# A change to a kernel

A Trainium2 kernel in raw Bass. Each change is traced through the code before it is run; then its result is given, and at the end why.

## The inputs

The reference program's inputs, by name, type and shape:

~~~text
x: float32 [32, 128, 128]
ctx_1024: float32 [32, 128, 128]
L0_attn_W_in: float32 [128, 642]
L0_attn_conv_w: float32 [4, 1, 384]
L0_attn_conv_b: float32 [384]
L0_attn_dt_bias: float32 [2]
L0_attn_A_log: float32 [2]
L0_attn_D: float32 [2]
L0_attn_norm_scale: float32 [256]
L0_attn_W_out: float32 [256, 128]
L0_xattn_wq: float32 [128, 128]
L0_xattn_wk: float32 [128, 128]
L0_xattn_wv: float32 [128, 128]
L0_xattn_wo: float32 [128, 128]
L0_ffn_router_w: float32 [8, 128]
L0_ffn_gate_w: float32 [8, 512, 128]
L0_ffn_up_w: float32 [8, 512, 128]
L0_ffn_down_w: float32 [8, 128, 512]
~~~

## The kernel

This version passes the check below. Parts that the changes do not touch are left out, as marked.

~~~python
from contextlib import ExitStack
import concourse.bass as bass
from concourse import mybir
F32 = mybir.dt.float32
F32R = mybir.dt.float32r
BF16 = mybir.dt.bfloat16
I32 = mybir.dt.int32
ALU = mybir.AluOpType
ACT = mybir.ActivationFunctionType
AX_X = mybir.AxisListType.X
P = 128
EPS = 1e-5
NEG = -30000.0
def build(nc, t, out):
    NB, S, D = t["x"].shape
# ... lines 16 to 19 left out
    NPAIR = NB // 2
# ... lines 21 to 26 left out
    with ExitStack() as ctx:
# ... lines 28 to 30 left out
        def sem(name):
            return ctx.enter_context(nc.semaphore(name))
        def sem2(name):
            return [sem(name + "0"), sem(name + "1")]
        bank = [ctx.enter_context(nc.psum_tensor(f"bank{i}", [P, 512], F32)) for i in range(8)]
# ... lines 36 to 51 left out
        after = sb("after", [P, P])
# ... lines 53 to 120 left out
        NE = t["L0_ffn_gate_w"].shape[0]
        F = t["L0_ffn_gate_w"].shape[1]
        FC = F // P
        TOPK = 2
        TOKENS = NB * S
        NTILE = TOKENS * TOPK // P + NE
# ... lines 127 to 133 left out
        before = sb("before", [P, P], BF16)
# ... lines 135 to 140 left out
        tile_no = sb("tile_no", [1, NTILE])
# ... lines 142 to 159 left out
        passed = sb("passed", [1, NTILE, NE - 1])
        passed_c = sb("passed_c", [1, NTILE, NE - 1])
        tile_e = sb("tile_e", [1, NTILE])
        tile_r = sb("tile_r", [1, NTILE])
        tile_v = sb("tile_v", [1, NTILE])
        tile_col = sb("tile_col", [1, NTILE], I32)
        tile_row = sb("tile_row", [1, NTILE], I32)
        pad_at = sb("pad_at", [1, NE], I32)
        wg = [sb(f"wg{i}", [P, NE * F], F32R) for i in range(2)]
        wu = [sb(f"wu{i}", [P, NE * F], F32R) for i in range(2)]
        wd = sb("wd", [P, NE * F])
# ... lines 171 to 174 left out
        sg = [sb(f"sg{q}", [P, F]) for q in range(2)]
        hid = [sb(f"hid{q}", [P, F]) for q in range(2)]
        hT = [sb(f"hT{q}", [P, F]) for q in range(2)]
# ... lines 178 to 202 left out
        s_dtx = sem("dt_exp")
        split_hi, split_lo = sem("split_hi"), sem("split_lo")
        bc_ps, z_ps, x_ps = sem("bc_ps"), sem("z_ps"), sem2("x_ps")
        t_bc_r, z_ev, t_x_r = sem("t_bc_r"), sem("z_ev"), sem2("t_x_r")
        bc_gated, x_gated, xdt_r = sem("bc_gated"), sem2("x_gated"), sem2("xdt_r")
        ua_r, sg_ps, e_r = sem2("ua_r"), sem2("sg_ps"), sem2("e_r")
        w_raw, w_r = sem2("w_raw"), sem2("w_r")
        y_ps, y_r, sq_r = sem2("y_ps"), sem2("y_r"), sem2("sq_r")
        o_ps, o_ev = sem2("o_ps"), sem2("o_ev")
        s_out = sem("out_written")
        rg_r = sem("rg_r")
        ln_x, ln_s, ln_v, ln_r, ln_d = sem("ln_x"), sem("ln_s"), sem("ln_v"), sem("ln_r"), sem("ln_done")
        ln_e = sem("ln_e")
        s_wx = sem("attn_weights_loaded")
        s_wT = sem("attn_weights_T")
        s_wTr = sem("attn_weights_T_ready")
        s_wop = sem("wo_pad_written")
        a_ld = sem2("a_loaded")
        tr_ps, aT_r, qk_ps, qa_r, q_st, v_ps, v_r = (sem(n) for n in ("tr_ps", "aT_r", "qk_ps", "qa_r", "q_split", "v_ps", "v_r"))
        scr_w, st_ld = sem2("scratch_written"), sem2("stack_loaded")
        s_ps, red = sem2("s_ps"), sem("red")
        nm_s, nmT_ps, nmT_r = sem("nm_split"), sem("nmT_ps"), sem("nmT_r")
        t_ps, p_r, pv_ps, att_r = sem("t_ps"), sem("p_r"), sem("pv_ps"), sem("att_r")
        z2_ps, lnz, inv_r, an_r, o2_ps, o2_r = (sem(n) for n in ("z2_ps", "lnz", "inv_r", "an_r", "o2_ps", "o2_r"))
        spare_w = sem("spare_written")
        early_done = sem("early_phases_done")
        c3, rw_ld, rw_t, rw_r = sem("consts3"), sem("rw_loaded"), sem("rw_turned"), sem("rw_ready")
        pad_w, pad_d = sem("pad_row_written"), sem("pad_rows_placed")
        row_c, r_tr, r_T, r_lg = sem("row_copied"), sem("r_tr"), sem("r_T"), sem("r_logits")
# ... lines 232 to 238 stand in the diff
        p_sc = sem2("parts_scattered")
        f_ld = sem2("f_loaded")
        f_c, f_v, f_rr, f_bb, f_n, f_w = sem("f_chain"), sem("f_v"), sem("f_rr"), sem("f_bb"), sem("f_n"), sem2("f_written")
        block = ctx.enter_context(nc.Block())
        def hand_over(eng):
            eng.drain().then_inc(early_done, 1)
            eng.wait_ge(early_done, 5)
        NW = 9
        def wait(eng, s, v):
            if not isinstance(v, int) or v > 0:
                eng.wait_ge(s, v)
        def wait_apart(eng, s, v, written=0):
            eng.wait_ge(s, v)
            if eng is nc.gpsimd:
                wait(eng, spare_w, written)
                nc.gpsimd.tensor_tensor(spare_pool[:, :], minus_half[0:1, 0:1], minus_half[0:1, 0:1], ALU.add).then_inc(spare_w, 1)
# ... lines 255 to 261 stand in the diff
            body(NPAIR - 1, 1, False, False, NPAIR // 2 - 1)
        @block.sync
        def _(sp):
            for g in range(2):
                sp.dma_start(x_nat[:, 4 * g:4 * g + 4, :], x_rows[:, 4 * g:4 * g + 4, :]).then_inc(s_xl[g], 16)
            sp.dma_start(w_in[:, :], t["L0_attn_W_in"]).then_inc(s_win, 16)
            sp.dma_start(cw[:, :, :].rearrange("p k c -> p (k c)"),
                         t["L0_attn_conv_w"].rearrange("k a c -> a (k c)").to_broadcast([P, TAPS * CC])).then_inc(s_w, 16)
            sp.dma_start(cb[:, :], t["L0_attn_conv_b"][None, :].to_broadcast([3, CC])).then_inc(s_w, 16)
            sp.dma_start(w_out[:, :, :], t["L0_attn_W_out"].rearrange("(h p) e -> p h e", p=P)).then_inc(s_w, 16)
            with nc.allow_non_contiguous_dma(reason="256 scales, once"):
                sp.dma_start(nscale[:, :], t["L0_attn_norm_scale"].rearrange("(h p) -> p h", p=P)).then_inc(s_w, 16)
            for dst, name in ((a_log, "A_log"), (dt_bias, "dt_bias"), (d_skip, "D")):
                sp.dma_start(dst[:, :], t["L0_attn_" + name][None, :].to_broadcast([P, NH])).then_inc(s_w, 16)
            for g in range(2, NB // 4):
                sp.dma_start(x_nat[:, 4 * g:4 * g + 4, :], x_rows[:, 4 * g:4 * g + 4, :]).then_inc(s_xl[g], 16)
            for k in ("wq", "wk", "wv", "wo"):
                sp.dma_start(wx_nat[k][:, :], t["L0_xattn_" + k]).then_inc(s_wx, 16)
            sp.wait_ge(s_wTr, 4)
            for h in range(HEADS):
                g, q = divmod(h, HG)
                sp.dma_start(wo_pad[32 * q:32 * q + HD, g, :], wx_T["wo"][HD * h:HD * h + HD, :]).then_inc(s_wop, 16)
            def load_a(n, p):
                sp.wait_ge(ln_d, n + 1)
                if not isinstance(n, int) or n >= 2:
                    sp.wait_ge(tr_ps, n - 1)
                sp.dma_start(a_in[p][:, 0, :, :], x_nat[:, bass.ds(n * 2, 2), :]).then_inc(a_ld[p], 16)
                sp.dma_start(a_in[p][:, 1, :, :], ctx_rows[:, bass.ds(n * 2, 2), :]).then_inc(a_ld[p], 16)
            def restack(n, p, k):
                sp.wait_ge(q_st, 3 * n + 3)
# ... lines 292 to 307 left out
            def body(n, p, nxt, nxt2, turn):
                if nxt:
                    restack(n + 1, 1 - p, turn + p)
                if nxt2:
                    load_a(n + 2, p)
            pairs(sp, body)
            sp.wait_ge(ln_d, 2 * NPAIR)
# ... lines 315 to 317 left out
            def load_w(k, e):
                if k < 2:
                    src = srcs[k][bass.ds(e, 1), :, :].rearrange("e (c f) d -> f (e c) d", c=FC)
                else:
                    src = srcs[k][bass.ds(e, 1), :, :].rearrange("e h (c f) -> h (e c) f", c=FC)
# ... lines 323 to 325 left out
            with sp.Fori(0, NE - 1) as e:
                for k in range(3):
                    sp.wait_ge(wn_tr, e * 3 + k + 1)
# ... lines 329 to 332 left out
            for k in range(2):
                sp.wait_ge(sc_d[k], 16 * 4 * NPAIR // 2)
            for e in range(NE):
                at = sp.value_load(pad_at[0:1, e:e + 1], min_val=e * CAP, max_val=e * CAP + TOKENS)
                sp.dma_start(slots[bass.ds(at, P), :], pad_rows[:, :]).then_inc(pad_w, 16)
            sp.wait_ge(pad_w, 16 * NE + 16)
            def load_tile(i, q):
                at = sp.value_load(tile_row[0:1, bass.ds(i, 1)], min_val=0, max_val=PAD_ROW)
                sp.dma_start(xs_in[q][:, :], slots[bass.ds(at, P), :]).then_inc(xs_ld[q], 16)
            load_tile(0, 0)
            load_tile(1, 1)
            with sp.Fori(0, NTILE // 2 - 1) as i:
# ... lines 345 to 347 left out
            for q in range(2):
                sp.wait_ge(p_sc[q], 16 * NTILE // 2)
            by_token = parts[0:TOKENS * TOPK, :].rearrange("(k m s) d -> s k m d", k=TOPK, s=S)
            def load_y(g, q):
                for k in range(TOPK):
                    sp.dma_start(y_in[q][:, k, :, :], by_token[:, k, bass.ds(g * 4, 4), :]).then_inc(f_ld[q], 16)
            def store(g, q):
                sp.wait_ge(f_n, g + 1)
                sp.dma_start(out_rows[:, bass.ds(g * 4, 4), :], f_o[q][:, :, :]).then_inc(f_w[q], 16)
            load_y(0, 0)
            load_y(1, 1)
            with sp.Fori(0, NG // 2 - 1) as i:
# ... lines 360 to 367 left out
        def _(pool):
# ... lines 369 to 404 left out
            def ua_step(n, j):
                wait(pool, sg_ps[j], n)
                nc.gpsimd.tensor_tensor(ua[j][:, :, :], upto[:, :, :],
                                        dt_a[:, bass.ds(n * 2 + j, 1), :].rearrange("p b h -> p (b h)")[:, :, None].to_broadcast([P, NH, S]),
# ... lines 409 to 425 left out
            def body(n, p, nxt, nxt2, turn):
                for j in range(2):
                    if nxt:
                        ua_step(n + 1, j)
                    skip_step(n, j)
                rms_step(n, p)
                ln_rstd(n, p, 0)
            pairs(pool, body)
            def body(n, p, nxt, nxt2, turn):
                ln_rstd(n, p, NPAIR)
            pairs(pool, body)
# ... lines 437 to 454 left out
            const3(nc.gpsimd.iota(tile_no[:, :], pattern=[[1, NTILE]], base=0, channel_multiplier=0, allow_small_or_imprecise_dtypes=True))
            const3(nc.gpsimd.memset(minus_half4[:, :], -0.5))
            assert made[0] == C3N
            def scatter(n, p, j, k):
# ... lines 459 to 461 left out
                nc.gpsimd.indirect_dma_start(out=slots, out_offset=bass.IndirectOffsetOnAxis(ap=slot_i[p][:, 2 * j + k:2 * j + k + 1], axis=0),
                                             in_=row[p][k][:, j, :], in_offset=None).then_inc(sc_d[p], 16)
            def body(n, p, nxt, nxt2, turn):
                for j in range(2):
                    for k in range(TOPK):
                        scatter(n, p, j, k)
            pairs(pool, body)
            with pool.Fori(0, NTILE // 2) as i:
                for q in range(2):
                    wait_apart(pool, m_y, i * 2 + q + 1, i * 2 + q + NPAIR)
                    nc.gpsimd.indirect_dma_start(out=parts, out_offset=bass.IndirectOffsetOnAxis(ap=part_i[q][:, 0:1], axis=0),
                                                 in_=y_out[q][:, :], in_offset=None).then_inc(p_sc[q], 16)
            with pool.Fori(0, NG // 2) as i:
# ... lines 475 to 484 left out
        def _(pe):
# ... lines 486 to 502 left out
            def front_bc(n, p):
                pe.wait_ge(split_lo, n + 1)
                wait(pe, bc_gated, n)
                o = bank[0][:, 0:2 * S]
                pe.matmul(o, cb_rows[:, DI:CC], half_ones[:, :], start=True, stop=False)
                for k in range(TAPS):
                    for wt, xx in ((wconv_h, xh), (wconv_h, xl), (wconv_l, xh)):
                        last = pe.matmul(o, wt[:, k, DI:CC], xx[p][:, :, k:k + S], start=False,
                                         stop=(k == TAPS - 1 and wt is wconv_l))
                last.then_inc(bc_ps, 1)
            def front_z(n, p):
                wait(pe, z_ev, n)
                for h in range(NH):
                    o = bank[1][:, h * 2 * S:(h + 1) * 2 * S]
                    for q, (wt, xx) in enumerate(((wz_h, xh), (wz_h, xl), (wz_l, xh))):
# ... lines 518 to 520 left out
            def front_x(n, p, j):
                wait(pe, x_gated[j], n)
                o = bank[2 + j][:, 0:DI]
                pe.matmul(o, half_ones[:, 0:P], cb_rows[:, 0:DI], start=True, stop=False)
                for k in range(TAPS):
                    for xx, wt in ((xh, wconv_h), (xl, wconv_h), (xh, wconv_l)):
                        last = pe.matmul(o, xx[p][:, j, k:k + S], wt[:, k, 0:DI], start=False,
                                         stop=(k == TAPS - 1 and wt is wconv_l))
                last.then_inc(x_ps[j], 1)
            def seg(n, p, j):
                pe.wait_ge(bc_gated, n + 1)
                pe.wait_ge(ua_r[j], n + 1)
                wait(pe, w_raw[j], n)
# ... lines 534 to 538 left out
            def yy(n, p, j):
                pe.wait_ge(w_r[j], n + 1)
                pe.wait_ge(xdt_r[j], n + 1)
                if j == 0:
                    wait(pe, y_r[1], n)
# ... lines 544 to 549 left out
            def oo(n, p, j):
                pe.wait_ge(sq_r[j], n + 1)
                if j == 0:
                    wait(pe, o_ev[1], n)
# ... lines 554 to 564 left out
            def body(n, p, nxt, nxt2, turn):
                seg(n, p, 0)
                if nxt:
                    front_bc(n + 1, 1 - p)
                seg(n, p, 1)
                if nxt:
                    front_z(n + 1, 1 - p)
                yy(n, p, 0)
                if nxt:
                    front_x(n + 1, 1 - p, 0)
                yy(n, p, 1)
                oo(n, p, 0)
                if nxt:
                    front_x(n + 1, 1 - p, 1)
                oo(n, p, 1)
            pairs(pe, body)
            pe.wait_ge(s_wx, 64)
            for k, name in enumerate(("wq", "wk", "wv", "wo")):
                last = pe.transpose(bank[0][:, k * P:(k + 1) * P], wx_nat[name][:, :], ident[:, :])
            last.then_inc(s_wT, 4)
            def front_tr(n, p, k):
                pe.wait_ge(a_ld[p], k * 32 + 32)
                wait(pe, v_r, n)
# ... lines 588 to 591 left out
            def front_qk(n, p):
                pe.wait_ge(aT_r, n + 1)
                wait(pe, q_st, 3 * n)
# ... lines 595 to 601 left out
            def scores(n, p, j, g, k):
                m = n * 2 + j
                if g == 0:
                    pe.wait_ge(st_ld[p], k * 96 + 96)
                    wait(pe, nmT_r, m)
                if g >= 2:
                    pe.wait_ge(red, m * 4 + g - 1)
                elif g == 1:
                    wait(pe, red, m * 4)
# ... lines 611 to 622 left out
            def scores_T(n, p, j, g):
# ... lines 624 to 628 left out
                else:
                    wait(pe, p_r, m * 4)
# ... lines 631 to 638 left out
            def values(n, p, j, g):
                m = n * 2 + j
                pe.wait_ge(p_r, m * 4 + g + 1)
                if g == 0:
                    pe.wait_ge(v_r, n + 1)
                    wait(pe, att_r, m)
# ... lines 645 to 649 left out
            def sums(n, j):
                m = n * 2 + j
                pe.wait_ge(att_r, m + 1)
                wait(pe, ln_x, (m + NPAIR * 2))
# ... lines 654 to 668 left out
            def body(n, p, nxt, nxt2, turn):
                if nxt:
                    front_tr(n + 1, 1 - p, turn + p)
                for g in range(HG):
                    scores_T(n, p, 0, g)
                    if g == 0 and nxt:
                        front_qk(n + 1, 1 - p)
                        front_v(n + 1, 1 - p)
                    scores(n, p, 1, g, turn)
                    if g:
                        values(n, p, 0, g - 1)
                values(n, p, 0, 3)
                turn_max(n, 1)
                sums(n, 0)
                for g in range(HG):
                    scores_T(n, p, 1, g)
                    if g == 1:
                        out_proj(n, 0)
                    if nxt:
                        scores(n + 1, 1 - p, 0, g, turn + p)
                    if g:
                        values(n, p, 1, g - 1)
                values(n, p, 1, 3)
                if nxt:
                    turn_max(n + 1, 0)
                sums(n, 1)
                out_proj(n, 1)
            pairs(pe, body)
            pe.wait_ge(ln_d, 2 * NPAIR)
            hand_over(pe)
            pe.wait_ge(rw_ld, 16)
            pe.transpose(bank[0][:, 0:NE], rw_nat[:, :], ident[0:NE, 0:NE]).then_inc(rw_t, 1)
# ... lines 701 to 707 stand in the diff
            pe.wait_ge(rw_r, 1)
            pe.wait_ge(c3, C3N)
            def body(n, p, nxt, nxt2, turn):
                pe.wait_ge(row_c, n + 1)
                for j in range(2):
                    last = pe.transpose(bank[4][:, j * P:(j + 1) * P], row[p][0][:, j, 0:D], ident[:, :])
                last.then_inc(r_tr, 1)
                pe.wait_ge(r_T, n + 1)
                for j in range(2):
                    last = pe.matmul(bank[5][:, j * NE:(j + 1) * NE], x2T[p][:, j * S:(j + 1) * S], rw_T[:, :], start=True, stop=True)
                last.then_inc(r_lg, 1)
                pe.wait_ge(rt, n * RT + 8)
                pe.matmul(bank[6][:, 0:NE], before[:, :], both[p][:, 0, :], start=True, stop=True)
                pe.matmul(bank[6][:, NE:2 * NE], before[:, :], both[p][:, 1, :], start=True, stop=False)
                pe.matmul(bank[6][:, NE:2 * NE], ones_b[:, :], both[p][:, 0, :], start=False, stop=True)
                pe.matmul(bank[6][:, 2 * NE:3 * NE], ones_b[:, :], both[p][:, 0, :], start=True, stop=False)
                pe.matmul(bank[6][:, 2 * NE:3 * NE], ones_b[:, :], both[p][:, 1, :], start=False, stop=True).then_inc(r_cnt, 1)
            pairs(pe, body)
            pe.wait_ge(tab, TABN)
            def turn_tile(i, q, turn):
                pe.wait_ge(xs_ld[q], turn * 16 + 16)
                wait(pe, m_lo, i)
                pe.transpose(bank[0][:, 0:P], xs_in[q][:, 0:D], ident[:, :]).then_inc(m_tr, 1)
            def gate_up(i, q):
                col = pe.value_load(tile_col[0:1, bass.ds(i, 1)], min_val=0, max_val=(NE - 1) * F)
                pe.wait_ge(m_lo, i + 1)
                for w, b, s_, free, in ((wg, bank[1], m_g, m_sg), (wu, bank[2], m_u, m_hid)):
                    wait(pe, free, i)
                    for z_, (xx, part) in enumerate(((xeh, 0), (xel, 0), (xeh, 1))):
                        last = pe.matmul(b[:, :], xx[q][:, :], w[part][:, bass.ds(col, F)], start=(z_ == 0), stop=(z_ == 2))
                    last.then_inc(s_, 1)
            def turn_hid(i, q):
                pe.wait_ge(m_hid, i + 1)
                wait(pe, m_hT, i)
                for c in range(FC):
                    last = pe.transpose(bank[3][:, c * P:(c + 1) * P], hid[q][:, c * P:(c + 1) * P], ident[:, :])
                last.then_inc(m_ht, 1)
            def down(i, q):
                col = pe.value_load(tile_col[0:1, bass.ds(i, 1)], min_val=0, max_val=(NE - 1) * F)
                pe.wait_ge(m_hT, i + 1)
                wait(pe, m_y, i)
                for c in range(FC):
                    last = pe.matmul(bank[4][:, 0:D], hT[q][:, c * P:(c + 1) * P], wd[:, bass.ds(col + c * P, P)],
                                     start=(c == 0), stop=(c == FC - 1))
# ... lines 752 to 758 stand in the diff
                body(NTILE - 1, 1, False, NTILE // 2 - 1)
            def first():
                turn_tile(0, 0, 0)
                gate_up(0, 0)
            def body(i, q, nxt, turn):
                if nxt:
                    turn_tile(i + 1, 1 - q, turn + q)
                turn_hid(i, q)
                if nxt:
                    gate_up(i + 1, 1 - q)
                down(i, q)
            tiles(pe, first, body)
        @block.scalar
        def _(act):
            nc.scalar.preload_act_table_set("natural_log_exp_and_others")
            for g in range(NB // 4):
                act.wait_ge(s_xtr, g + 1)
                nc.scalar.activation(xT[:, 4 * g:4 * g + 4, :], bank[g % 2][:, :].rearrange("p (b s) -> p b s", b=4),
                                     ACT.Copy).then_inc(s_xT, 1)
            act.wait_ge(s_w, 16 * 7)
            nc.scalar.activation(a_neg[:, :], a_log[:, :], ACT.Exp).then_inc(s_aprep, 1)
            act.wait_ge(s_dt, 1)
            nc.scalar.activation(dt_e[:, :, :], dt_v[:, :, :], ACT.Abs).then_inc(s_dtx, 1)
            act.wait_ge(s_dtx, 1)
            nc.scalar.activation(dt_e[:, :, :], dt_e[:, :, :], ACT.Exp, scale=-1.0).then_inc(s_dtx, 1)
            act.wait_ge(s_dtx, 2)
            nc.scalar.activation(dt_e[:, :, :], dt_e[:, :, :], ACT.Ln, bias=1.0).then_inc(s_dtx, 1)
            nc.scalar.preload_act_table_set("exp_and_others")
            def hi(n, p):
                if not isinstance(n, int) or n >= 2:
                    act.wait_ge(x_ps[1], n - 1)
                nc.scalar.activation(xh[p][:, :, TAPS - 1:TAPS - 1 + S], xT[:, bass.ds(n * 2, 2), :], ACT.Copy).then_inc(split_hi, 1)
# ... lines 791 to 793 left out
            def z_copy(n, p):
# ... lines 795 to 797 left out
                nc.scalar.activation(z_sb[p][:, :, :].rearrange("p h s -> p (h s)"), bank[1][:, :], ACT.Copy).then_inc(z_ev, 1)
# ... lines 799 to 801 left out
            def xdt_step(n, p, j):
# ... lines 803 to 805 left out
                for h in range(NH):
                    last = nc.scalar.activation(xdt[p][j][:, h * P:(h + 1) * P], x_s[j][:, h * P:(h + 1) * P], ACT.Copy,
                                                scale=dt_half[:, bass.ds(n * 2 + j, 1), h])
                last.then_inc(xdt_r[j], 1)
            def e_step(n, j):
                act.wait_ge(sg_ps[j], n + 1)
                wait(act, w_raw[j], n)
                nc.scalar.activation(e_sb[j][:, :, :].rearrange("p h s -> p (h s)"), bank[4 + j][:, S:S + NH * S],
                                     ACT.Exp).then_inc(e_r[j], 1)
            def sq_step(n, j):
                act.wait_ge(y_r[j], n + 1)
                wait(act, o_ps[j], n)
# ... lines 818 to 827 left out
            def body(n, p, nxt, nxt2, turn):
                e_step(n, 0)
                if nxt:
                    tanh_bc(n + 1)
                e_step(n, 1)
                if nxt:
                    z_copy(n + 1, 1 - p)
                sq_step(n, 0)
                if nxt:
                    tanh_x(n + 1, 0)
                    xdt_step(n + 1, 1 - p, 0)
                sq_step(n, 1)
                if nxt2:
                    hi(n + 2, p)
                if nxt:
                    tanh_x(n + 1, 1)
                    xdt_step(n + 1, 1 - p, 1)
            pairs(act, body)
            for k, name in enumerate(("wq", "wk", "wv", "wo")):
                act.wait_ge(s_wT, 4)
                nc.scalar.activation(wx_T[name][:, :], bank[0][:, k * P:(k + 1) * P], ACT.Copy).then_inc(s_wTr, 1)
            nc.scalar.preload_act_table_set("natural_log_exp_and_others")
            def copy_aT(n, p):
                act.wait_ge(tr_ps, n + 1)
                nc.scalar.activation(a_T[p][:, :, :].rearrange("p a s -> p (a s)"), bank[0][:, :], ACT.Copy).then_inc(aT_r, 1)
            def first_part(n, p, k):
# ... lines 854 to 856 left out
                nc.scalar.activation(qk_part[p][:, 0, :, :].rearrange("p a s -> p (a s)"), bank[1][:, :], ACT.Copy).then_inc(qa_r, 1)
            def copy_v(n, p):
                act.wait_ge(v_ps, n + 1)
                for j in range(2):
                    last = nc.scalar.activation(v_pad[p][j][:, :, 0:HD],
                                                bank[0][:, j * P:(j + 1) * P].rearrange("p (h d) -> p h d", d=HD), ACT.Copy)
# ... lines 863 to 867 left out
            def copy_att(n, j):
                m = n * 2 + j
                act.wait_ge(pv_ps, m + 1)
                nc.scalar.activation(att[j][:, :], bank[6][:, :], ACT.Copy).then_inc(att_r, 1)
            def invert(n, j):
                m = n * 2 + j
                act.wait_ge(z2_ps, m + 1)
                nc.scalar.activation(inv[j][:, :], bank[7][:, :], ACT.Ln).then_inc(lnz, 1)
                act.wait_ge(lnz, m + 1)
                nc.scalar.activation(inv[j][:, :], inv[j][:, :], ACT.Exp, scale=-1.0).then_inc(inv_r, 1)
            copy_aT(0, 0)
            first_part(0, 0, 0)
            copy_v(0, 0)
            def body(n, p, nxt, nxt2, turn):
                if nxt:
                    copy_aT(n + 1, 1 - p)
                for g in range(HG):
                    exps(n, 0, g)
                    if g == 0 and nxt:
                        first_part(n + 1, 1 - p, turn + p)
                if nxt:
                    copy_v(n + 1, 1 - p)
                copy_att(n, 0)
                invert(n, 0)
                for g in range(HG):
                    exps(n, 1, g)
                copy_att(n, 1)
                invert(n, 1)
            pairs(act, body)
# ... lines 897 to 906 stand in the diff
                    act.wait_ge(sc_d[p], turn * 64)
                for k in range(TOPK):
                    nc.scalar.activation(row[p][k][:, :, 0:D], x_nat[:, bass.ds(n * 2, 2), :], ACT.Copy)
                    last = nc.scalar.activation(row[p][k][:, :, D + 1], place[:, bass.ds(n * 2, 2), k], ACT.Copy)
                last.then_inc(row_c, 1)
            copy_row(0, 0, 0)
            def body(n, p, nxt, nxt2, turn):
                if nxt:
                    copy_row(n + 1, 1 - p, turn + p)
                act.wait_ge(r_tr, n + 1)
                nc.scalar.activation(x2T[p][:, :], bank[4][:, 0:2 * S], ACT.Copy).then_inc(r_T, 1)
                act.wait_ge(rt, n * RT + 5)
                nc.scalar.activation(ex[p][:, :, :], ex[p][:, :, :], ACT.Exp).then_inc(r_ex, 1)
            pairs(act, body)
            nc.scalar.preload_act_table_set("silu_and_others")
            def hi_tile(i, q):
                act.wait_ge(m_tr, i + 1)
                if not isinstance(i, int) or i >= 2:
                    act.wait_ge(m_u, i - 1)
                nc.scalar.activation(xeh[q][:, :], bank[0][:, 0:P], ACT.Copy).then_inc(m_hi, 1)
            def silu(i, q):
                act.wait_ge(m_g, i + 1)
                if not isinstance(i, int) or i >= 2:
                    act.wait_ge(m_hid, i - 1)
                nc.scalar.activation(sg[q][:, :], bank[1][:, :], ACT.Silu).then_inc(m_sg, 1)
            def copy_hT(i, q):
                act.wait_ge(m_ht, i + 1)
                if not isinstance(i, int) or i >= 2:
                    act.wait_ge(m_o, i - 1)
                nc.scalar.activation(hT[q][:, :], bank[3][:, :], ACT.Copy).then_inc(m_hT, 1)
            hi_tile(0, 0)
            silu(0, 0)
# ... lines 939 to 949 stand in the diff
                wait(act, f_w[q], turn * 16)
                for b in range(4):
                    last = nc.scalar.activation(f_o[q][:, b, :], fin[q][:, b, :], ACT.Identity, bias=f_b[q][:, b:b + 1],
                                                scale=f_r[q][:, b:b + 1])
                last.then_inc(f_n, 1)
            for q in range(2):
                norm(q, q, 0)
            with act.Fori(1, NG // 2) as i:
                for q in range(2):
                    norm(i * 2 + q, q, i)
        @block.vector
        def _(dve):
            made = [0]
            def prep(ins):
                made[0] += 1
                ins.then_inc(s_prep, 1)
                dve.wait_ge(s_prep, made[0])
            dve.wait_ge(s_w, 16 * 7)
            dve.wait_ge(s_win, 16)
            dve.wait_ge(s_pool, 10)
            prep(nc.vector.tensor_copy(wz_h[:, :], w_in[:, 0:DI]))
            prep(nc.vector.tensor_tensor(wz_l[:, :], w_in[:, 0:DI], wz_h[:, :].bitcast(F32), ALU.subtract))
            for k in range(TAPS):
                prep(nc.vector.tensor_tensor(wconv[:, k, :], cw[:, k, :], w_in[:, ZX:ZX + CC], ALU.mult))
            prep(nc.vector.tensor_copy(cb_part[0][:, :], cb[:, :]))
            prep(nc.vector.tensor_copy(wconv_h[:, :, :], wconv[:, :, :]))
            prep(nc.vector.tensor_tensor(wconv_l[:, :, :], wconv[:, :, :], wconv_h[:, :, :].bitcast(F32), ALU.subtract))
            prep(nc.vector.tensor_tensor(cb_rest[:, :], cb[:, :], cb_part[0][:, :], ALU.subtract))
            prep(nc.vector.tensor_copy(cb_part[1][:, :], cb_rest[:, :]))
            prep(nc.vector.tensor_tensor(cb_part[2][:, :], cb_rest[:, :], cb_part[1][:, :], ALU.subtract))
# ... lines 980 to 983 left out
            nc.vector.nop().then_inc(s_cbrow, 1)
# ... lines 985 to 1000 left out
            def lo(n, p):
                dve.wait_ge(split_hi, n + 1)
                nc.vector.tensor_tensor(xl[p][:, :, TAPS - 1:TAPS - 1 + S], xT[:, bass.ds(n * 2, 2), :],
                                        xh[p][:, :, TAPS - 1:TAPS - 1 + S].bitcast(F32), ALU.subtract).then_inc(split_lo, 1)
            def gate_bc(n, p):
# ... lines 1006 to 1008 left out
                for half, dst in ((0, b_sb[p]), (NS, c_sb[p])):
                    last = nc.vector.scalar_tensor_tensor(out=dst[:, :], in0=t_bc[half:half + NS, :], scalar=1.0,
                                                          in1=bank[0][half:half + NS, 0:2 * S], op0=ALU.add, op1=ALU.mult)
                last.then_inc(bc_gated, 1)
            def gate_x(n, j):
                dve.wait_ge(t_x_r[j], n + 1)
                wait(dve, xdt_r[j], n)
                nc.vector.scalar_tensor_tensor(out=x_s[j][:, :], in0=t_x[j][:, :], scalar=1.0, in1=bank[2 + j][:, 0:DI],
                                               op0=ALU.add, op1=ALU.mult).then_inc(x_gated[j], 1)
            def w_step(n, j):
                dve.wait_ge(e_r[j], n + 1)
                wait(dve, y_ps[j], n)
# ... lines 1021 to 1023 left out
            def y_step(n, p, j):
                dve.wait_ge(y_ps[j], n + 1)
                dve.wait_ge(z_ev, n + 1)
                wait(dve, o_ps[j], n)
                wait(dve, sq_r[j], n)
# ... lines 1029 to 1041 left out
            def ln_first(n, p):
                dve.wait_ge(rg_r, n + 1)
                for j in range(2):
                    nc.vector.scalar_tensor_tensor(out=xr[p][j][:, None, :], in0=pr[p][j][:, None, :], scalar=r_gate[p][:, j:j + 1],
                                                   in1=x_nat[:, bass.ds(n * 2 + j, 1), :], op0=ALU.mult, op1=ALU.add).then_inc(ln_x, 1)
                ln_stats(n, p, 0)
            def ln_norm(n, p, base):
                dve.wait_ge(ln_r, n + base + 1)
                for j in range(2):
                    last = nc.vector.tensor_scalar(x_nat[:, bass.ds(n * 2 + j, 1), :], xr[p][j][:, None, :], mv[p][:, j, 0:1],
                                                   r_ln[p][:, j:j + 1], ALU.subtract, ALU.mult)
# ... lines 1053 to 1059 left out
            def body(n, p, nxt, nxt2, turn):
                w_step(n, 0)
                if nxt:
                    gate_bc(n + 1, 1 - p)
                w_step(n, 1)
                y_step(n, p, 0)
                if nxt:
                    gate_x(n + 1, 0)
                y_step(n, p, 1)
                if nxt2:
                    lo(n + 2, p)
                o_step(n, p, 0)
                if nxt:
                    gate_x(n + 1, 1)
                o_step(n, p, 1)
                ln_first(n, p)
                ln_norm(n, p, 0)
            pairs(dve, body)
            def split_qk(n, p):
                dve.wait_ge(qa_r, n + 1)
                qk = bank[1][:, :].rearrange("p (a s) -> p a s", a=2)
                nc.vector.tensor_tensor(qk_rest[:, :, :], qk, qk_part[p][:, 0, :, :], ALU.subtract).then_inc(q_st, 1)
# ... lines 1082 to 1084 left out
                nc.vector.tensor_tensor(qk_part[p][:, 2, :, :], qk_rest[:, :, :], qk_part[p][:, 1, :, :], ALU.subtract).then_inc(q_st, 1)
# ... lines 1086 to 1091 left out
            def split_max(n, j):
# ... lines 1093 to 1096 left out
                nc.vector.scalar_tensor_tensor(out=nm_rest[j][:, :], in0=mx[j][:, :], scalar=-1.0, in1=nm_part[j][:, 0, :],
                                               op0=ALU.mult, op1=ALU.subtract).then_inc(nm_s, 1)
# ... lines 1099 to 1101 left out
                nc.vector.tensor_tensor(nm_part[j][:, 2, :], nm_rest[j][:, :], nm_part[j][:, 1, :], ALU.subtract).then_inc(nm_s, 1)
            def copy_nmT(n, j):
                m = n * 2 + j
                dve.wait_ge(nmT_ps, m + 1)
                nc.vector.tensor_copy(nm_T[j][:, :], bank[2][0:NPART * HEADS, 0:P // 2].bitcast(BF16)).then_inc(nmT_r, 1)
            def normalise(n, j):
                m = n * 2 + j
                dve.wait_ge(inv_r, m + 1)
                nc.vector.tensor_tensor(att[j][:, :], att[j][:, :], inv[j][:, :], ALU.mult).then_inc(an_r, 1)
            def residual(n, p, j):
                m = n * 2 + j
                dve.wait_ge(o2_ps, m + 1)
                nc.vector.tensor_tensor(xr[p][j][:, None, :], x_nat[:, bass.ds(m, 1), :], bank[7][:, None, 0:D], ALU.add).then_inc(ln_x, 1)
            split_qk(0, 0)
            reduce_max(0, 0)
            split_max(0, 0)
            copy_nmT(0, 0)
            def body(n, p, nxt, nxt2, turn):
                if nxt:
                    split_qk(n + 1, 1 - p)
                reduce_max(n, 1)
                split_max(n, 1)
                copy_nmT(n, 1)
                normalise(n, 0)
                residual(n, p, 0)
                if nxt:
                    reduce_max(n + 1, 0)
                    split_max(n + 1, 0)
                    copy_nmT(n + 1, 0)
                normalise(n, 1)
                residual(n, p, 1)
                ln_stats(n, p, NPAIR)
# ... lines 1134 to 1147 stand in the diff
                def link(ins, apart=False):
                    at[0] += 1
                    ins.then_inc(rt, 1)
                    if apart:
                        wait_apart(dve, rt, n * RT + at[0])
                    else:
                        dve.wait_ge(rt, n * RT + at[0])
                dve.wait_ge(r_lg, n + 1)
                link(nc.vector.tensor_copy(lg[p][:, :, :], bank[5][:, 0:2 * NE].rearrange("p (b e) -> p b e", e=NE)), apart=True)
                nc.vector.max(top[p][:, 0, :], lg[p][:, 0, :])
                link(nc.vector.max(top[p][:, 1, :], lg[p][:, 1, :]), apart=True)
                nc.vector.max_index(top_i[p][:, 0, :], top[p][:, 0, :], lg[p][:, 0, :])
                link(nc.vector.max_index(top_i[p][:, 1, :], top[p][:, 1, :], lg[p][:, 1, :]))
                link(nc.vector.tensor_tensor(ex[p][:, :, 0:NE], lg[p][:, :, :], top[p][:, :, 0:1].to_broadcast([P, 2, NE]), ALU.subtract))
                link(nc.vector.tensor_tensor(ex[p][:, :, NE], top[p][:, :, 1], top[p][:, :, 0], ALU.subtract))
                link(nc.vector.tensor_copy(top_f[p][:, :, :], top_i[p][:, :, 0:TOPK]))
                link(nc.vector.tensor_tensor(hot[p][:, :, :, :].rearrange("p b k e -> p (b k) e"),
                                             top_f[p][:, :, :].rearrange("p b k -> p (b k)")[:, :, None].to_broadcast([P, 2 * TOPK, NE]),
                                             iota_e[:, None, :].to_broadcast([P, 2 * TOPK, NE]), ALU.is_equal))
                link(nc.vector.tensor_tensor(both[p][:, :, :], hot[p][:, :, 0, :], hot[p][:, :, 1, :], ALU.add))
                dve.wait_ge(r_ex, n + 1)
                link(nc.vector.tensor_reduce(esum[p][:, :], ex[p][:, :, 0:NE], AX_X, ALU.add))
                if not isinstance(n, int) or n >= 2:
                    dve.wait_ge(sc_d[p], turn * 64)
                link(nc.vector.reciprocal(row[p][0][:, :, D], esum[p][:, :]))
                link(nc.vector.tensor_tensor(row[p][1][:, :, D], row[p][0][:, :, D], ex[p][:, :, NE], ALU.mult))
                dve.wait_ge(r_cnt, n + 1)
                link(nc.vector.tensor_tensor(pos[p][:, :, :], bank[6][:, 0:2 * NE].rearrange("p (b e) -> p b e", e=NE),
                                             base[:, None, :].to_broadcast([P, 2, NE]), ALU.add))
# ... lines 1177 to 1190 left out
            dve.wait_ge(rt, NPAIR * RT)
            link(nc.vector.tensor_tensor(cnt[:, :], base[one, :], e_base[one, :], ALU.subtract))
            link(nc.vector.tensor_scalar(ntile[:, :], cnt[:, :], 1.0 / P, (P - 1) / (2.0 * P), ALU.mult, ALU.add))
            link(nc.vector.tensor_scalar(ntile[:, :], ntile[:, :], ROUND, ROUND, ALU.add, ALU.subtract))
# ... lines 1195 to 1198 left out
            link(nc.vector.tensor_tensor(passed[:, :, :], start[:, None, 1:NE].to_broadcast([1, NTILE, NE - 1]),
                                         tile_no[:, :, None].to_broadcast([1, NTILE, NE - 1]), ALU.is_le))
            link(nc.vector.tensor_reduce(tile_e[:, :], passed[:, :, :], AX_X, ALU.add))
            link(nc.vector.tensor_tensor(passed_c[:, :, :], passed[:, :, :], coef[:, None, :].to_broadcast([1, NTILE, NE - 1]), ALU.mult))
# ... lines 1203 to 1209 left out
            link(nc.vector.tensor_scalar(tile_col[:, :], tile_e[:, :], float(F), None, ALU.mult))
            link(nc.vector.tensor_copy(pad_at[:, :], base[one, :]))
            assert at[0] == TABN, at
            def lo_tile(i, q):
                dve.wait_ge(m_hi, i + 1)
                nc.vector.tensor_tensor(xel[q][:, :], bank[0][:, 0:P], xeh[q][:, :].bitcast(F32), ALU.subtract).then_inc(m_lo, 1)
# ... lines 1216 to 1221 left out
            def scale_out(i, q, turn):
                dve.wait_ge(m_o, i + 1)
                wait(dve, p_sc[q], turn * 16)
# ... lines 1225 to 1239 left out
            with dve.Fori(0, NTILE // 2 - 2) as i:
# ... lines 1241 to 1246 left out
            lo_tile(NTILE - 1, 1)
            mul_up(NTILE - 1, 1)
            scale_out(NTILE - 2, 0, NTILE // 2 - 1)
            scale_out(NTILE - 1, 1, NTILE // 2 - 1)
            def finish(g, q, turn):
                FC_ = 8
                dve.wait_ge(f_ld[q], turn * 32 + 32)
                wait(dve, f_n, g - 1) if isinstance(g, int) else dve.wait_ge(f_n, g - 1)
                nc.vector.tensor_tensor(fin[q][:, :, :], y_in[q][:, 0, :, :], y_in[q][:, 1, :, :], ALU.add).then_inc(f_c, 1)
                dve.wait_ge(f_c, g * FC_ + 1)
                nc.vector.tensor_tensor(fin[q][:, :, :], fin[q][:, :, :], x_nat[:, bass.ds(g * 4, 4), :], ALU.add).then_inc(f_c, 1)
# ... lines 1258 to 1267 left out
                dve.nop().then_inc(f_c, 4)
# ... lines 1269 to 1273 left out
            with dve.Fori(1, NG // 2) as i:
# ... lines 1275 to 1299 left out
~~~

## The check

Each version is built for the chip and then run in the instruction-level simulator with its race detector on. The run must end, and the outputs must be finite and agree with the reference within bounds. A version can fail by a data race, a semaphore race, a deadlock, NaN or inf, wrong values, a read of memory that it has not written, or a refusal by the build. The simulator fills memory that was never written with NaN and refuses most reads of bytes that still belong to an earlier tile.

## Change 1, to the kernel above

~~~diff
--- before.py
+++ after.py
@@ -232,7 +232,7 @@
         rt, r_ex, r_cnt, r_slot, sc_d = sem("rt_chain"), sem("r_ex"), sem("r_cnt"), sem("r_slot"), sem2("scattered")
         tab = sem("table_chain")
         wn_ld = [sem(f"wn_ld{k}") for k in range(3)]
-        wn_tr, wn_hi, wn_lo = sem("wn_tr"), sem("wn_hi"), sem("wn_lo")
+        wn_tr, wn_hi, wn_free = sem("wn_tr"), sem("wn_hi"), [sem(f"wn_free{k}") for k in range(3)]
         xs_ld = sem2("xs_loaded")
         m_tr, m_hi, m_lo, m_g, m_u = (sem(n) for n in ("m_tr", "m_hi", "m_lo", "m_g", "m_u"))
         m_sg, m_hid, m_ht, m_hT, m_o, m_y, m_ix = (sem(n) for n in ("m_sg", "m_hid", "m_ht", "m_hT", "m_o", "m_y", "m_ix"))
@@ -255,7 +255,9 @@
             else:
                 nc.vector.memset(spare_dve[:, :], 0.0)
         def pairs(eng, body):
-            with eng.Fori(0, NPAIR // 2 - 1) as i:
+            body(0, 0, True, True, 0)
+            body(1, 1, True, True, 0)
+            with eng.Fori(1, NPAIR // 2 - 1) as i:
                 body(i * 2, 0, True, True, i)
                 body(i * 2 + 1, 1, True, True, i)
             body(NPAIR - 2, 0, True, False, NPAIR // 2 - 1)
@@ -701,7 +703,7 @@
             with pe.Fori(0, NE) as e:
                 for k in range(3):
                     pe.wait_ge(wn_ld[k], e * 16 + 16)
-                    wait(pe, wn_lo, e * 3 + k - 2) if k == 2 else pe.wait_ge(wn_lo, e * 3)
+                    pe.wait_ge(wn_free[k], e + 1)
                     for c in range(FC):
                         last = pe.transpose(bank[1 + k][:, c * P:(c + 1) * P], w_nat[k][:, c, :], ident[:, :])
                     last.then_inc(wn_tr, 1)
@@ -752,7 +754,9 @@
                 last.then_inc(m_o, 1)
             def tiles(eng, first, body):
                 first()
-                with eng.Fori(0, NTILE // 2 - 1) as i:
+                body(0, 0, True, 0)
+                body(1, 1, True, 0)
+                with eng.Fori(1, NTILE // 2 - 1) as i:
                     body(i * 2, 0, True, i)
                     body(i * 2 + 1, 1, True, i)
                 body(NTILE - 2, 0, True, NTILE // 2 - 1)
@@ -897,10 +901,11 @@
             hand_over(act)
             act.wait_ge(rw_t, 1)
             nc.scalar.activation(rw_T[:, :], bank[0][:, 0:NE], ACT.Copy).then_inc(rw_r, 1)
+            act.nop().then_inc(wn_free[2], 1)
             with act.Fori(0, NE) as e:
                 for k, dst in enumerate((wg[0], wu[0], wd)):
                     act.wait_ge(wn_tr, e * 3 + k + 1)
-                    nc.scalar.activation(dst[:, bass.ds(e * F, F)], bank[1 + k][:, :], ACT.Copy).then_inc(wn_hi, 1)
+                    nc.scalar.activation(dst[:, bass.ds(e * F, F)], bank[1 + k][:, :], ACT.Copy).then_inc(wn_hi if k < 2 else wn_free[2], 1)
             act.wait_ge(c3, C3N)
             def copy_row(n, p, turn):
                 if not isinstance(n, int) or n >= 2:
@@ -939,11 +944,14 @@
             hi_tile(1, 1)
             copy_hT(0, 0)
             silu(1, 1)
-            with act.Fori(0, NTILE // 2 - 1) as i:
+            def turn_of_tiles(i):
                 for q in range(2):
                     hi_tile(i * 2 + 2 + q, q)
                     copy_hT(i * 2 + 1 + q, 1 - q)
                     silu(i * 2 + 2 + q, q)
+            turn_of_tiles(0)
+            with act.Fori(1, NTILE // 2 - 1) as i:
+                turn_of_tiles(i)
             copy_hT(NTILE - 1, 1)
             def norm(g, q, turn):
                 act.wait_ge(f_bb, g + 1)
@@ -1134,14 +1142,13 @@
                 ln_norm(n, p, NPAIR)
             pairs(dve, body)
             hand_over(dve)
+            for k in range(2):
+                dve.nop().then_inc(wn_free[k], 1)
             with dve.Fori(0, NE) as e:
-                for k, dst in enumerate((wg, wu, None)):
-                    dve.wait_ge(wn_hi, e * 3 + k + 1)
-                    if dst is None:
-                        dve.nop().then_inc(wn_lo, 1)
-                        continue
+                for k, dst in enumerate((wg, wu)):
+                    dve.wait_ge(wn_hi, e * 2 + k + 1)
                     nc.vector.tensor_tensor(dst[1][:, bass.ds(e * F, F)], bank[1 + k][:, :],
-                                            dst[0][:, bass.ds(e * F, F)].bitcast(F32), ALU.subtract).then_inc(wn_lo, 1)
+                                            dst[0][:, bass.ds(e * F, F)].bitcast(F32), ALU.subtract).then_inc(wn_free[k], 1)
             dve.wait_ge(c3, C3N)
             def route(n, p, turn):
                 at = [0]
~~~

### Trace

1. The hunks in order.
   - Semaphores: `wn_lo` goes and `wn_free[0..2]` comes, two more in total.
   - `pairs`: the first pair of bodies is issued with Python ints 0 and 1, and the loop runs from 1. This affects every engine's phases.
   - PE weight loop: its wait becomes `wn_free[k] >= e + 1`; banks 1, 2 and 3 are written.
   - `tiles`: bodies 0 and 1 are peeled.
   - ACT: a nop increments `wn_free[2]`, and the k == 2 copy increments `wn_free[2]` instead of `wn_hi`.
   - ACT tile loop: peeled through `turn_of_tiles`.
   - DVE: two nops increment `wn_free[0]` and `wn_free[1]`; the loop covers wg and wu only and waits `wn_hi >= e*2 + k + 1`.

2. Weight loop, e = 0. PE waits for 1 on each `wn_free`. DVE issues its two nops right after `hand_over(dve)`. ACT issues its nop after `act.wait_ge(rw_t, 1)` and the rw_T copy, and `rw_t` comes from the PE transpose issued before the loop. No cycle exists at the start. A nop's increment does not wait for the rw_T copy in flight, so could PE's bank 3 write meet that copy? The copy reads bank 0 and the loop writes banks 1 to 3, so they are disjoint. Earlier users of banks 1 to 3 ended before `hand_over`, which drains each engine and waits for five counts.

3. The rest of e = 0. PE raises `wn_tr` to 1, 2, 3. ACT waits 1, copies bank 1 and sets `wn_hi` = 1; waits 2, copies bank 2 and sets `wn_hi` = 2; waits 3, copies bank 3 and sets `wn_free[2]` = 2. DVE waits `wn_hi` 1 and 2, subtracts from banks 1 and 2, and sets `wn_free[0]` and `wn_free[1]` to 2.

4. Middle trip, e = 3. PE waits 4 on each. `wn_free[0]` = 4 means the nop plus subtractions e = 0, 1, 2. Subtraction e = 2 waited for `wn_hi >= 5`, the ACT copy out of bank 1, so both readers of bank 1 have finished. Bank 2 is the same with 6. Bank 3 has one reader, ACT, and `wn_free[2]` = 4 is the nop plus three copies. Last trip, e = NE-1: waits NE, with NE-1 finished users plus the nop. The counts agree, and the final values NE+1 are unused.

5. Can a different increment meet one of these waits? `wn_free[2]` is raised by a sequencer nop and by ACT copies. The first such copy waits `wn_tr >= 3`, which PE posts only after its own wait for 1 passed. `wn_free[0]` works the same through `wn_hi`. Each wait's value is reached by exactly one chain of increments.

6. PE can now run ahead: bank 1 of e+1 while ACT reads bank 2 or 3 of e. The Trainium skill's PSUM page forbids two engines in one bank and quadrant at once; here the banks differ. ACT may copy bank 1 of e+1 while DVE subtracts from bank 2 of e: different banks again, and the destination slices `bass.ds(e * F, F)` differ. ACT and DVE do not meet in one bank, because DVE's read follows `wn_hi`. SP's reload of `w_nat` still waits on `wn_tr`, which is unchanged; the DMA lines themselves are left out.

7. Removed order: DVE used to wait for `wn_hi >= e*3 + 3`, so PE's later `pe.wait_ge(tab, TABN)` also covered the wd copies. Now DVE no longer waits for them through `wn_hi`. Who orders the last wd copy before `down` reads wd, and before `turn_hid` overwrites bank 3? ACT issues that copy, then `copy_row`, whose last activation increments `row_c`. PE runs `pe.wait_ge(row_c, n + 1)` before any tile. ScalarE is a strict FIFO per the skill's TensorE page, and the increment fires at an engine instruction's completion. `row_c` itself is already posted only on the last of several activations while PE reads the first one's result. Thus every wd copy and bank 3 read precedes the tile loop.

8. wg[0] and wu[0]: ACT to `wn_hi` to DVE, then DVE's `tab` chain to PE. wg[1] and wu[1]: DVE subtractions, followed on the same engine by the `tab` links. Banks 1 and 2 are free for `gate_up` by the same path. DVE's destination tuple is now `(wg, wu)`, and `dst[1]` and `dst[0]` index the two parts correctly.

9. `pairs` with ints. Does an int argument drop a needed wait? `copy_row(1, 1, 0)` skips `sc_d[1] >= 0`, which was always true. `copy_row(2, 0, 1)` waits `sc_d[0] >= 64`. `route(0, ...)` and `route(1, ...)` skip only waits for `turn*64` = 0. `hi(2, 0)` waits `x_ps[1] >= 1`, and `load_a(2, 0)` waits `tr_ps >= 1`. `front_tr(1, 1, 0)` waits `a_ld[1] >= 32` and `front_tr(2, 0, 1)` waits `a_ld[0] >= 64`. These equal the register values of the old trip 0. The helper `wait` skips only ints of 0 or less.

10. Loop bounds: the old loop covered pairs 0 to NPAIR//2-2, and the new text covers 0 by hand and the rest in the loop. The load `for g in range(2, NB // 4)` suggests NB of at least 12, so trip 0 existed. Int slices through `bass.ds` are already used by the tail bodies. `wait_apart` on Pool still runs once per body issued, so `spare_w` counts keep step. Parts of `restack` and `scatter` are left out and are not judged.

11. `tiles` peeled: `turn_tile(1, 1, 0)` waits `xs_ld[1] >= 16`; `turn_tile(2, 0, 1)` waits `xs_ld[0] >= 32`, the old values. `gate_up(1, 1)`, `down(0, 0)`, `gate_up(2, 0)` and `down(1, 1)` add four `value_load` calls; int indices are already used by `gate_up(0, 0)`. SP already unrolls NE such loads, so the form is legal, though the register limit is not stated.

12. ACT `turn_of_tiles(0)`: `hi_tile(2, 0)` waits `m_u >= 1`; `copy_hT(1, 1)` skips `m_o >= 0`, which was empty; `silu(2, 0)` waits `m_hid >= 1`; `hi_tile(3, 1)` waits 2; `copy_hT(2, 0)` waits `m_o >= 1`; `silu(3, 1)` waits 2. Trip 1 then starts at tile 4. The sequence is identical to before.

13. Semaphore space: the printed declarations number about 127, plus a modest unseen group, against the 256 on the core, of which some are reserved. Two more fit. A leftover `wn_lo` in an unseen line cannot be seen, and the printed uses are all converted.

14. Weighing: no certain fault was found. The riskiest access is PE's read of wd and its rewrite of bank 3 without DVE's former wait; `pe.wait_ge(row_c, n + 1)` closes it. The residual risk lies in the longer unrolled code and unseen lines. The forecast is that the version passes.

Verdict before the run: it passes the check (chance of passing: 90 in 100).

### Result

The version passed the check.

## Why change 1 passed

A near version failed with a semaphore race:

~~~text
SemaphoreRace: PE (I-2999) waits for semaphore $219 wn_lo >= 4, which can be met by DVE (I-5201) (incremented it to 4) and also by DVE (I-5221) (incremented it to 6): on hardware the wait may pass after either.
~~~

From that version to this one (the hunks that bear on the fault; 2 others are left out):

~~~diff
--- before.py
+++ after.py
@@ -233,5 +233,5 @@
         tab = sem("table_chain")
         wn_ld = [sem(f"wn_ld{k}") for k in range(3)]
-        wn_tr, wn_hi, wn_lo = sem("wn_tr"), sem("wn_hi"), sem("wn_lo")
+        wn_tr, wn_hi, wn_free = sem("wn_tr"), sem("wn_hi"), [sem(f"wn_free{k}") for k in range(3)]
         xs_ld = sem2("xs_loaded")
         m_tr, m_hi, m_lo, m_g, m_u = (sem(n) for n in ("m_tr", "m_hi", "m_lo", "m_g", "m_u"))
@@ -704,5 +704,5 @@
                 for k in range(3):
                     pe.wait_ge(wn_ld[k], e * 16 + 16)
-                    pe.wait_ge(wn_lo, e * 3 + k + 1)
+                    pe.wait_ge(wn_free[k], e + 1)
                     for c in range(FC):
                         last = pe.transpose(bank[1 + k][:, c * P:(c + 1) * P], w_nat[k][:, c, :], ident[:, :])
@@ -900,8 +902,9 @@
             act.wait_ge(rw_t, 1)
             nc.scalar.activation(rw_T[:, :], bank[0][:, 0:NE], ACT.Copy).then_inc(rw_r, 1)
+            act.nop().then_inc(wn_free[2], 1)
             with act.Fori(0, NE) as e:
                 for k, dst in enumerate((wg[0], wu[0], wd)):
                     act.wait_ge(wn_tr, e * 3 + k + 1)
-                    nc.scalar.activation(dst[:, bass.ds(e * F, F)], bank[1 + k][:, :], ACT.Copy).then_inc(wn_hi, 1)
+                    nc.scalar.activation(dst[:, bass.ds(e * F, F)], bank[1 + k][:, :], ACT.Copy).then_inc(wn_hi if k < 2 else wn_free[2], 1)
             act.wait_ge(c3, C3N)
             def copy_row(n, p, turn):
@@ -1137,13 +1143,11 @@
             pairs(dve, body)
             hand_over(dve)
-            dve.nop().then_inc(wn_lo, 3)
+            for k in range(2):
+                dve.nop().then_inc(wn_free[k], 1)
             with dve.Fori(0, NE) as e:
-                for k, dst in enumerate((wg, wu, None)):
-                    dve.wait_ge(wn_hi, e * 3 + k + 1)
-                    if dst is None:
-                        dve.nop().then_inc(wn_lo, 1)
-                        continue
+                for k, dst in enumerate((wg, wu)):
+                    dve.wait_ge(wn_hi, e * 2 + k + 1)
                     nc.vector.tensor_tensor(dst[1][:, bass.ds(e * F, F)], bank[1 + k][:, :],
-                                            dst[0][:, bass.ds(e * F, F)].bitcast(F32), ALU.subtract).then_inc(wn_lo, 1)
+                                            dst[0][:, bass.ds(e * F, F)].bitcast(F32), ALU.subtract).then_inc(wn_free[k], 1)
             dve.wait_ge(c3, C3N)
             def route(n, p, turn):
~~~

The easiest place to break is the refill of banks 1 to 3, because a wait on a count is sound only if no increment that it did not count can supply that count in place of one that it counted; here that takes each of them ordered after the wait or after the increments that it counted. The near version kept one `wn_lo`: `dve.nop().then_inc(wn_lo, 3)`, then subtractions making 4 and 5, then a nop making 6. PE waited for `e * 3 + k + 1`, so 4 at e = 1, k = 0. The message says that DVE I-5201 (to 4) or DVE I-5221 (to 6) can meet it. By this count I-5221, which made 6, is the k == 2 nop. The Trainium skill's PSUM page says that a nop's increment waits only for dispatch of earlier work, so it can land while a subtraction still reads PSUM.

The passing version waits with `pe.wait_ge(wn_free[k], e + 1)`. Each semaphore gets one opening nop, and then only the bank's last reader: `.then_inc(wn_free[k], 1)` on DVE for banks 1 and 2, the wd copy on ACT for bank 3. That reader runs only after `wn_tr` has risen, which needs PE past its previous wait, so increments never overlap.

The older kernel also mixed nops and subtractions, but its waits asked for `e * 3`, the full sum, which needs every increment.

The trace in hindsight. The forecast was right. Step 5 decided it: the opening nop is consumed before any copy or subtraction can raise the same semaphore. Steps 3 and 4 give the counts: 2 after e = 0 on each, 4 at e = 3, with `wn_hi >= 5` and 6 guarding e = 2. Step 7 correctly replaced DVE's former wait with `row_c`. Step 10 rests on an inference about NB, and steps 6, 10 and 13 leave unprinted lines unjudged. The pass settles for the build and simulator the doubts over the four added `value_load` calls in step 11 and a leftover `wn_lo` in step 13. The near version's effect on a chip was not run.

To carry over. When a semaphore mixes nop increments with compute increments, check for each wait whether a later nop's increment could supply the count while an earlier compute instruction is still running. One semaphore per bank, with each reader's increment gated by the previous wait, closes this.
